# A change to a kernel

A Trainium2 kernel in raw Bass for eight cores. Each change is traced through the code before it is run; then its result is given, and at the end why.

## The inputs

From the reference program:

~~~python
kernel_name = 'mk_early_fusion_embed_d1_tok_img768_r4_5ec75c'
~~~

The reference program's inputs, by name, type and shape, before any split over the cores:

~~~text
x: float32 [32, 3, 96, 96]
x_txt: int32 [32, 128]
mask_BS_i1_0: int32 [32, 128]
L0_tok_gamma: float32 [3840]
L0_tok_beta: float32 [3840]
L0_tok_W: float32 [3840, 192]
L0_tok_b: float32 [192]
L0_txt_emb_word: float32 [8000, 192]
L0_txt_emb_pos: float32 [1024, 192]
L0_txt_emb_ln_s: float32 [192]
L0_txt_emb_ln_b: float32 [192]
L0_txt_Wq: float32 [4, 192, 192]
L0_txt_bq: float32 [4, 192]
L0_txt_Wk: float32 [4, 192, 192]
L0_txt_bk: float32 [4, 192]
L0_txt_Wv: float32 [4, 192, 192]
L0_txt_bv: float32 [4, 192]
L0_txt_Wo: float32 [4, 192, 192]
L0_txt_bo: float32 [4, 192]
L0_txt_ln1_s: float32 [4, 192]
L0_txt_ln1_b: float32 [4, 192]
L0_txt_W1: float32 [4, 192, 768]
L0_txt_b1: float32 [4, 768]
L0_txt_W2: float32 [4, 768, 192]
L0_txt_b2: float32 [4, 192]
L0_txt_ln2_s: float32 [4, 192]
L0_txt_ln2_b: float32 [4, 192]
L0_attn_Wi: float32 [192, 384]
L0_attn_bi: float32 [384]
L0_attn_Wconv: float32 [192, 4]
L0_attn_bconv: float32 [192]
L0_attn_Wdt: float32 [192, 192]
L0_attn_bdt: float32 [192]
L0_attn_WB: float32 [192, 3072]
L0_attn_bB: float32 [3072]
L0_attn_WC: float32 [192, 3072]
L0_attn_bC: float32 [3072]
L0_attn_A_log: float32 [192, 16]
L0_attn_D: float32 [192]
L0_attn_Wo: float32 [192, 192]
L0_attn_bo: float32 [192]
L0_ffn_slot_params: float32 [192, 8, 4]
L0_ffn_scale: float32 []
L0_ffn_W_down: float32 [8, 192, 24]
L0_ffn_b_down: float32 [8, 24]
L0_ffn_W_up: float32 [8, 24, 192]
L0_ffn_b_up: float32 [8, 192]
~~~

## The kernel

This version passes the check below. Parts that the changes do not touch are left out, as marked.

~~~python
from contextlib import ExitStack
import numpy as np
import concourse.bass as bass
from concourse import mybir
ALU = mybir.AluOpType
ACT = mybir.ActivationFunctionType
AX = mybir.AxisListType
F32 = mybir.dt.float32
BF16 = mybir.dt.bfloat16
F16 = mybir.dt.float16
I32 = mybir.dt.int32
P = 128
D = 192
D1 = D - P
NCORES = 8
B_ALL = 32
B = B_ALL // NCORES
S = 128
N_IMG = 36
T = N_IMG + S
L = 4
NH = 12
DH = D // NH
# ... lines 24 to 31 left out
NS = 16
KC = 4
W_SCALE = 64.0
Q_SCALE = DH ** -0.5 / W_SCALE
SLOTS = 32
NE = 8
NP_ = 4
# ... lines 39 to 47 stand in the diff
PASSES = ((0, 0, P), (1, 0, P), (0, 1, P), (2, 2, P), (3, 3, 97))
# ... lines 49 to 61 stand in the diff
        self.low_scale = sb("low_scale", [P, 1])
        self.b2_rows = sb("b2_rows", [P, 2, D])
# ... lines 64 to 67 left out
        self.attn_rows_loaded, self.ffn_rows_loaded = sem("attn_rows"), sem("ffn_rows")
        self.attn_high_done, self.attn_low_done = sem("attn_weights_high"), sem("attn_weights_low")
        self.ffn_high_done, self.ffn_low_done = sem("ffn_weights_high"), sem("ffn_weights_low")
    def load_attn(self, sp, l):
        w, raw = self.io["wqkv"][l], self.qkv_raw
        for dst, src in ((raw[:, 0], w[0:P]), (raw[0:D1, 1], w[P:D]), (raw[D1:P, 1], w[P:D]),
                         (raw[0:D1, 2], w[P:D]), (raw[D1:D1 + 1, 2], w[D:D + 1]), (raw[96:97, 2], w[D:D + 1])):
# ... lines 75 to 81 stand in the diff
    def load_ffn(self, sp, l):
        w, raw = self.io["w1"][l], self.w1_raw
        for dst, src in ((raw[:, 0], w[0:P]), (raw[0:D1, 1], w[P:D]), (raw[D1:P, 1], w[P:D]), (raw[0:D1, 2], w[P:D]),
                         (raw[D1:D1 + 1, 2], w[D:D + 1]), (raw[96:97, 2], w[D:D + 1]),
                         (self.w2_raw[:], self.io["w2"][l].rearrange("(c p) n -> p c n", p=P))):
            sp.dma_start(dst, src).then_inc(self.ffn_loaded, 16)
    def load_ffn_rows(self, sp, l):
        c = l % 2
        for dst, src in ((self.b2_rows[:, c], self.io["b2"][l].partition_broadcast(P)),
                         (self.ln2_s[:, c], self.io["ln2_s"][l].partition_broadcast(P)),
                         (self.ln2_b[:, c], self.io["ln2_b"][l].partition_broadcast(P))):
            sp.dma_start(dst, src).then_inc(self.ffn_rows_loaded, 16)
    def wait_attn_rows(self, engine, l):
        engine.wait_ge(self.attn_rows_loaded, 16 * self.N_ATTN_ROWS * (l + 1))
    def wait_ffn_rows(self, engine, l):
        engine.wait_ge(self.ffn_rows_loaded, 16 * self.N_FFN_ROWS * (l + 1))
    def attn_high(self, act, l):
# ... lines 99 to 102 left out
        scalar.mul(self.qkv_high3[:], self.qkv_raw[:, 2], self.low_scale[:, 0:1]).then_inc(self.attn_high_done, 1)
    def attn_low(self, dve, l):
        dve.wait_ge(self.attn_high_done, l + 1)
        vector = self.nc.vector
        w = self.qkv[:, l % 2]
        vector.scalar_tensor_tensor(w[:, 1], self.qkv_raw[:, 0], W_SCALE, w[:, 0], ALU.mult, ALU.subtract)
        vector.scalar_tensor_tensor(w[:, 3], self.qkv_raw[:, 2], W_SCALE, self.qkv_high3[:], ALU.mult, ALU.subtract).then_inc(self.attn_low_done, 1)
    def first_attn_low(self, pool):
        pool.wait_ge(self.attn_high_done, 1)
        w, raw, gpsimd = self.qkv[:, 0], self.qkv_raw, self.nc.gpsimd
        gpsimd.tensor_scalar(raw[:, 0:3:2], raw[:, 0:3:2], W_SCALE, None, ALU.mult).then_inc(self.attn_scaled, 1)
# ... lines 114 to 116 left out
    def ffn_high(self, act, l, part):
# ... lines 118 to 122 left out
        else:
            scalar.mul(self.w1_high3[:], self.w1_raw[:, 2], self.low_scale[:, 0:1])
            scalar.mul(self.w2[:, l % 2, 0], self.w2_raw[:], W_SCALE).then_inc(self.ffn_high_done, 1)
    def ffn_low(self, dve, l, part):
# ... lines 127 to 131 left out
        else:
            vector.scalar_tensor_tensor(w[:, 1], self.w1_raw[:, 0], W_SCALE, w[:, 0], ALU.mult, ALU.subtract)
            vector.scalar_tensor_tensor(w[:, 3], self.w1_raw[:, 2], W_SCALE, self.w1_high3[:], ALU.mult, ALU.subtract).then_inc(self.ffn_low_done, 1)
class SsmWeights:
    COLUMNS = NS * D // 4
    N_BUF = 2
    N_PIECES = 2 * NS * D // COLUMNS
    N_LOADS = 6
    def __init__(self, nc, sb, sem, io, low_scale):
# ... lines 141 to 147 stand in the diff
    def piece(self, i):
        name, w = (("wB", self.wB), ("wC", self.wC))[i // (self.N_PIECES // 2)]
        c = i % (self.N_PIECES // 2) * self.COLUMNS
        return name, w, slice(c, c + self.COLUMNS)
    def load(self, sp, i):
        name, _, at = self.piece(i)
        w, st = self.io[name][:, at], self.stage[:, i % self.N_BUF]
        if i >= self.N_BUF:
            sp.wait_ge(self.low_done, i - self.N_BUF + 1)
        for dst, src in ((st[:, 0], w[0:P]), (st[0:D1, 1], w[P:D]), (st[D1:P, 1], w[P:D]),
                         (st[0:D1, 2], w[P:D]), (st[D1:D1 + 1, 2], w[D:D + 1]), (st[96:97, 2], w[D:D + 1])):
            sp.dma_start(dst, src).then_inc(self.loaded[i % self.N_BUF], 16)
    def wait_loaded(self, engine, i):
        engine.wait_ge(self.loaded[i % self.N_BUF], 16 * self.N_LOADS * (i // self.N_BUF + 1))
    def make_high(self, act, i):
        _, w, at = self.piece(i)
        self.wait_loaded(act, i)
# ... lines 165 to 187 stand in the diff
def text_encoder(nc, io, sem, H, consts, weights, ssm_weights, small, key_bias, f_h, image_placed):
    ident, ident_bf, half, q_scale = (consts[k] for k in ("ident", "ident_bf", "half", "q_scale"))
    with ExitStack() as ctx:
        def sb(name, shape, dt=F32):
            return ctx.enter_context(nc.sbuf_tensor(name, shape, dt))
        def psum(name, shape, dt=F32):
            return ctx.enter_context(nc.psum_tensor(name, shape, dt))
# ... lines 195 to 202 stand in the diff
        rstd = sb("rstd", [P, 2])
        var_eps = sb("var_eps", [P, 2])
        h_b2 = sb("h_b2", [P, B, D])
        score = psum("txt_scores", [P, 4, 512])
        bank = [score[:, i] for i in range(4)] + [psum(f"txt_bank{i}", [P, 512]) for i in range(4, 8)]
# ... lines 208 to 211 left out
        shift = sb("shift", [P, 4, 3, S], BF16)
        probsT = sb("probsT", [P, 4, 3, S])
# ... lines 214 to 220 stand in the diff
        s_sc, s_max, s_shift, s_scT, s_exp = sem("scores_done"), sem("max_done"), sem("shift_done"), sem("scoresT_done"), sem("exp_done")
        s_q, s_kv = sem("q_done"), sem("kv_done")
        s_kh, s_qh = sem("k_high"), sem("q_high")
        s_qe, s_ke, s_qv = sem("q_copied"), sem("k_copied"), sem("q_valid_done")
        s_pv, s_rd, s_oTe = sem("pv_done"), sem("reciprocal_steps"), sem("oT_done")
        s_wo, s_xadd, s_st, s_stat = sem("wo_done"), sem("attn_added"), sem("attn_bn"), sem("attn_stats")
        s_h, s_pc, s_hb = sem("attn_h_written"), sem("attn_pool_steps"), sem("h_with_b2")
        s_ag, f_ag = sem("attn_aggr"), sem("ffn_aggr")
        f_1, f_g, f_2 = sem("ffn1_done"), sem("gelu_done"), sem("ffn2_done")
        f_c, f_st, f_stat = sem("ffn_added"), sem("ffn_bn"), sem("ffn_stats")
# ... lines 231 to 234 left out
        def attn_nth(g):
            return 2 * B * (g // B) + g % B
# ... lines 237 to 251 stand in the diff
                    sp.wait_ge(s_h, B * (l - 1) + 1)
# ... lines 253 to 274 stand in the diff
            def _(pe):
                def x_transposed(n, u):
                    if n:
                        pe.wait_ge(s_xl, n)
                    nc.tensor.transpose(bank[7][:, 0:S], H[:, u, 0:P], ident[:])
                    nc.tensor.transpose(bank[7][0:D1, S:2 * S], H[:, u, P:D], ident[:]).then_inc(s_xT, 1)
                def attn_x_transposed(g):
                    l, u = divmod(g, B)
                    pe.wait_ge(f_h, g + 1 if l else B)
                    x_transposed(attn_nth(g), u)
                def ffn_x_transposed(w):
                    pe.wait_ge(s_h, w + 1)
                    x_transposed(ffn_nth(w), w % B)
                def project_q(g):
# ... lines 289 to 292 left out
                    if g:
                        pe.wait_ge(s_qe, g)
                        pe.wait_ge(s_xadd, g - u if u < 2 else g - 2)
                    if g and u == 0:
                        pe.wait_ge(f_g, 2 * (g - 2) + 2)
# ... lines 298 to 305 left out
                def project_kv(g):
# ... lines 307 to 309 left out
                    pe.wait_ge(s_xl, attn_nth(g) + 1)
                    pe.wait_ge(weights.attn_low_done, l + 1)
# ... lines 312 to 318 stand in the diff
                                             start=(k == 0), stop=(k == len(PASSES) - 1))
                    for k, (a, b, rows) in enumerate(PASSES):
                        last = nc.tensor.matmul(bank[5][:, 3 * S:4 * S], xT16[0:rows, par, b, :], w_qkv[0:rows, a, 6 * P:7 * P],
                                                start=(k == 0), stop=(k == len(PASSES) - 1))
                    last.then_inc(s_kv, 1)
                def scores(g):
                    u = g % B
                    pe.wait_ge(s_qe, g + 1)
# ... lines 327 to 338 stand in the diff
                                last = nc.tensor.matmul(bank[r][:, i * S:(i + 1) * S], q16[at, g % 2, i, :], k16[at, g % 2, 0, i, :],
                                                        start=False, stop=True, skip_group_check=True)
                        last.then_inc(s_sc, 1)
# ... lines 342 to 351 stand in the diff
                                last = nc.tensor.matmul(bank[r][:, i * S:(i + 1) * S], k16[at, g % 2, part, i, :], q_valid[at, g % 2, i, :],
                                                        start=False, stop=(part == 1), skip_group_check=True)
                    last.then_inc(s_scT, 1)
                def outputs(g):
                    u = g % B
                    pe.wait_ge(s_qh, g + 1)
                    if g:
# ... lines 359 to 376 stand in the diff
                    pe.wait_ge(s_oTe, g + 1)
                    pe.wait_ge(s_qe, min(g + 3, (l + 1) * B))
                    if g:
# ... lines 380 to 387 stand in the diff
                    pe.wait_ge(s_xl, ffn_nth(w) + 1)
                    if u == 0 and chunks[0] == 0:
                        pe.wait_ge(weights.ffn_low_done, l + 1)
# ... lines 391 to 396 stand in the diff
                        out = ffn1_banks(w)[c // 4][:, (c % 4) * S:(c % 4 + 1) * S]
                        for k, (a, b, rows) in enumerate(PASSES):
                            last = nc.tensor.matmul(out, w1[0:rows, a, c * P:(c + 1) * P], xT16[0:rows, w % 2, b, :],
                                                    start=(k == 0), stop=(k == len(PASSES) - 1))
                        if c in (3, NF - 1):
                            last.then_inc(f_1, 1)
# ... lines 403 to 410 stand in the diff
                        if c in (0, 4):
# ... lines 412 to 429 left out
                for l in range(L):
# ... lines 431 to 438 left out
                    for u in range(B):
# ... lines 440 to 452 left out
                        elif u + 1 < B:
                            ffn1(g, (0, 4))
                        else:
                            ffn1(g, (4, NF))
                            ffn1(g + 1)
                        if u + 3 < B:
                            attn_x_transposed(g + u + 3)
                        if u + 1 < B:
# ... lines 461 to 468 stand in the diff
                    if l + 1 < L:
                        attn_x_transposed(g + B)
                    ffn2(g + 2)
                    if l + 1 < L:
# ... lines 473 to 479 left out
            def _(act):
# ... lines 481 to 487 left out
                def x_high(n):
# ... lines 489 to 492 left out
                    nc.scalar.copy(xT16[0:D1, n % 2, 2:4, :],
                                   bank[7][0:D1, S:2 * S].unsqueeze(1).to_broadcast([D1, 2, S])).then_inc(s_xh, 1)
# ... lines 495 to 498 left out
                def high_kv(g):
# ... lines 500 to 504 left out
                    copy_v(g, bank[5], slice(0, 4)).then_inc(s_kh, 1)
                def high_qv(g):
# ... lines 507 to 510 left out
                    copy_v(g, bank[4], slice(4, 6)).then_inc(s_qh, 1)
                def probabilities(g, r0):
                    act.wait_ge(s_scT, 2 * g + r0 // 2 + 1)
                    if g:
                        act.wait_ge(s_pv, g)
                    nc.scalar.activation(probsT[:, r0:r0 + 2].rearrange("p r i s -> p r (i s)"), score[:, r0:r0 + 2, 0:3 * S],
                                         ACT.Exp).then_inc(s_exp, 1)
                def denominators(g):
# ... lines 519 to 527 stand in the diff
                    for k, (lo, hi) in enumerate(GELU_HALVES):
                        act.wait_ge(f_1, 2 * w + k + 1)
                        nc.scalar.activation(fT[:, w % 2, lo:hi], ffn1_banks(w)[k], ACT.Gelu, scale=1.0 / W_SCALE).then_inc(f_g, 1)
                        act.wait_ge(f_g, 2 * w + k + 1)
# ... lines 532 to 537 left out
                for l in range(L):
# ... lines 539 to 547 left out
                    for u in range(B - 1):
# ... lines 549 to 557 left out
                            x_high(attn_nth(g + u + 3))
# ... lines 559 to 566 stand in the diff
                    gelu(g)
                    x_high(ffn_nth(g + 2))
                    gelu(g + 1)
                    gelu(g + 2)
# ... lines 571 to 587 stand in the diff
                    dve.wait_ge(s_xh, n + 1)
                    nc.vector.tensor_tensor(xT16[:, n % 2, 1, :], bank[7][:, 0:S], xT16[:, n % 2, 0, :], ALU.subtract)
                    nc.vector.tensor_tensor(xT16[D1:P, n % 2, 2, :], bank[7][0:D1, S:2 * S], xT16[0:D1, n % 2, 3, :],
                                            ALU.subtract).then_inc(s_xl, 1)
                def low_k(g):
                    dve.wait_ge(s_kh, g + 1)
                    nc.vector.scalar_tensor_tensor(k16[:, g % 2, 1].rearrange("p t s -> p (t s)"), bank[5][:, 0:3 * S], 1.0 / W_SCALE,
# ... lines 595 to 602 left out
                def residual(g):
                    l, u = divmod(g, B)
                    dve.wait_ge(s_wo, g + 1)
                    if u >= 2:
                        dve.wait_ge(s_h, g - 1)
                    elif l:
                        dve.wait_ge(f_h, B + g - 1)
                    nc.vector.tensor_tensor(xres[:, u % 2, :], bank[4][:, 0:D], H[:, u, :], ALU.add).then_inc(s_xadd, 1)
# ... lines 611 to 618 left out
                def residual_stats(g):
# ... lines 620 to 622 left out
                    dve.wait_ge(s_xadd, g + 1)
                    centred(g % 2, g, s_st, s_ag, s_stat, weights.ln1_s[:, l % 2])
                def attention_norm(g):
# ... lines 626 to 628 left out
                    nc.vector.scalar_tensor_tensor(H[:, u, :], xres[:, g % 2, :], rstd[:, g % 2:g % 2 + 1], weights.ln1_b[:, l % 2],
                                                   ALU.mult, ALU.add).then_inc(s_h, 1)
                def ffn_norm(w):
# ... lines 632 to 635 left out
                    nc.vector.scalar_tensor_tensor(H[:, u, :], xres[:, w % 2, :], rstd[:, w % 2:w % 2 + 1], weights.ln2_b[:, l % 2],
                                                   ALU.mult, ALU.add).then_inc(f_h, 1)
                def negative_max(g, r0):
                    dve.wait_ge(s_sc, 2 * g + r0 // 2 + 1)
                    if g:
                        dve.wait_ge(s_shift, 4 * (g - 1) + r0 + 2)
                    nc.vector.tensor_reduce(neg_max[:, r0:r0 + 2, :], score[:, r0:r0 + 2, 0:3 * S].rearrange("p r (i s) -> p r i s", i=3),
                                            AX.X, ALU.max, negate=True).then_inc(s_max, 1)
                def normalise(g):
# ... lines 645 to 652 stand in the diff
                        nc.vector.tensor_tensor(fT16[:, w % 2, 1, lo:hi], fT[:, w % 2, lo:hi], fT16[:, w % 2, 0, lo:hi], ALU.subtract).then_inc(f_fl, 1)
                def ffn_residual(w):
# ... lines 655 to 658 left out
                    if u >= 2:
                        dve.wait_ge(f_h, B + w - 1)
                    else:
                        dve.wait_ge(s_h, w + 3)
                    nc.vector.scalar_tensor_tensor(xres[:, par, :], ffn2_out(w), 1.0 / W_SCALE, h_b2[:, u, :], ALU.mult, ALU.add).then_inc(f_c, 1)
                    dve.wait_ge(f_c, w + 1)
# ... lines 665 to 671 stand in the diff
                nc.vector.memset(ones_v[:], 1.0).then_inc(s_const, 1)
                dve.wait_ge(s_nk, 1)
                nc.vector.tensor_scalar(no_key[:], row_max[:], 0.5 * MASKED, None, ALU.is_le).then_inc(s_nk, 1)
                nc.vector.memset(ssm_weights.stage[:, :, 2], 0.0).then_inc(s_const, 1)
                dve.wait_ge(s_const, 2)
                nc.vector.memset(ones_v[:, DH:2 * DH], 0.0)
# ... lines 678 to 680 left out
                nc.vector.tensor_scalar(pad_row[:, 1:], no_keys[0:1], float(N_PAD), None, ALU.mult).then_inc(s_valid, 1)
# ... lines 682 to 689 left out
                for l in range(L):
# ... lines 691 to 702 left out
                    for u in range(B - 1):
# ... lines 704 to 716 left out
                        if u + 2 < B:
# ... lines 718 to 736 stand in the diff
                    gelu_low(g)
# ... lines 738 to 740 left out
                        small.setup_slots(dve)
# ... lines 742 to 747 stand in the diff
                    ffn_norm(g + 1)
                    if l + 1 < L:
# ... lines 750 to 757 left out
                    if l + 1 < L:
                        halves_q(g + B)
                        gelu_low(g + 3)
                        negative_max(g + B, 0)
# ... lines 762 to 767 stand in the diff
                def attention_rstd(g):
                    par = g % 2
                    pool.wait_ge(s_stat, g + 1)
                    if g % B >= 2:
                        pool.wait_ge(s_h, g - 1)
                    elif g >= B:
                        pool.wait_ge(f_h, B + g - 1)
                    nc.gpsimd.tensor_tensor(rstd[:, par:par + 1], var_eps[:, par:par + 1], half[:], ALU.pow).then_inc(s_pc, 1)
                def ffn_rstd(w):
                    par = w % 2
                    pool.wait_ge(f_stat, w + 1)
                    if w % B >= 2:
                        pool.wait_ge(f_h, B + w - 1)
                    else:
                        pool.wait_ge(s_h, w + 3)
                    nc.gpsimd.tensor_tensor(rstd[:, par:par + 1], var_eps[:, par:par + 1], half[:], ALU.pow).then_inc(f_pc, 1)
                def h_plus_b2(w):
# ... lines 785 to 787 left out
                    pool.wait_ge(s_h, w + 1)
                    nc.gpsimd.tensor_tensor(h_b2[:, u, :], H[:, u, :], weights.b2_rows[:, l % 2], ALU.add).then_inc(s_hb, 1)
                def shifts(g, r0):
                    pool.wait_ge(s_max, 2 * g + r0 // 2 + 1)
                    if g:
                        pool.wait_ge(s_scT, 2 * (g - 1) + r0 // 2 + 1)
                    for r in (r0, r0 + 1):
                        nc.gpsimd.tensor_tensor(shift[:, r], key_bias[:, g % B:g % B + 1, :].to_broadcast([P, 3, S]),
                                                neg_max[:, r].unsqueeze(2).to_broadcast([P, 3, S]), ALU.add).then_inc(s_shift, 1)
# ... lines 797 to 804 left out
                for l in range(L):
# ... lines 806 to 813 left out
                    for u in range(B - 1):
# ... lines 815 to 818 left out
                        if u + 2 < B:
# ... lines 820 to 827 stand in the diff
                    h_plus_b2(g + LAST)
                    for u in range(B - 1):
                        ffn_rstd(g + u)
                    if l + 1 < L:
# ... lines 832 to 834 left out
def text_layout(x):
    def with_bias(w, b):
        return np.concatenate([w, b[:, None, :]], axis=1)
    wq = with_bias(x["L0_txt_Wq"], x["L0_txt_bq"])
    wk = with_bias(x["L0_txt_Wk"], x["L0_txt_bk"])
    wv = with_bias(x["L0_txt_Wv"], x["L0_txt_bv"])
    wq_tiles = np.zeros((L, D + 1, 3 * P), np.float32)
    wk_tiles = np.zeros((L, D + 1, 3 * P), np.float32)
    for r in range(4):
        for i, h in enumerate(HEADS_OF_GROUP[r]):
# ... lines 845 to 855 stand in the diff
        emb_ln_s=x["L0_txt_emb_ln_s"], emb_ln_b=x["L0_txt_emb_ln_b"],
        wqkv=np.concatenate([wq_tiles, wk_tiles, wv], axis=2), wo=wo,
        w1=with_bias(x["L0_txt_W1"], x["L0_txt_b1"]), w2=x["L0_txt_W2"], b2=x["L0_txt_b2"],
# ... lines 859 to 866 left out
def patch_embedding(nc, io, sem, H, H_img, consts, weights, small, key_bias, f_h, s_back):
    ident, half, band, q_scale = consts["ident"], consts["half"], consts["band"], consts["q_scale"]
    R = TOK_ROWS
    with ExitStack() as ctx:
        def sb(name, shape, dt=F32):
            return ctx.enter_context(nc.sbuf_tensor(name, shape, dt, side="right"))
# ... lines 873 to 877 left out
        mult = sb("tok_mult", [P, WF])
# ... lines 879 to 914 left out
        with nc.Block() as block:
            @block.sync
            def _(sp):
# ... lines 918 to 944 left out
            def _(dve):
# ... lines 946 to 1026 left out
            def _(act):
# ... lines 1028 to 1046 left out
            def _(pool):
# ... lines 1048 to 1063 left out
            def _(pe):
# ... lines 1065 to 1097 left out
    mult = np.zeros((3, 18, 18), np.float32)
# ... lines 1099 to 1111 left out
        self.engine, self.semaphore, self.per, self.j, self.n = engine, semaphore, per, j, 0
# ... lines 1113 to 1116 left out
    def wait(self, n=None):
# ... lines 1118 to 1123 left out
        self.nc, self.io = nc, io
# ... lines 1125 to 1133 left out
        self.scale = sb("slot_scale", [P, 1])
# ... lines 1135 to 1140 left out
        io = self.io
        for dst, src in ((self.raw0[:], io["slot_params"][0:P]), (self.raw1[:], io["slot_params"][P:D]),
                         (self.scale[:], io["slot_scale"].partition_broadcast(P)), (self.a_log[:], io["a_log"])):
            sp.dma_start(dst, src).then_inc(self.l_s, 16)
    def load_late(self, sp):
        io = self.io
        for dst, src in ((self.wconv[:], io["wconv"]), (self.wi0[:], io["wi"][0:P]), (self.wi1[:], io["wi"][P:D + 1]),
                         (self.wdt0[:], io["wdt"][0:P]), (self.wdt1[:], io["wdt"][P:D + 1]),
                         (self.wso0[:], io["wso"][0:P]), (self.wso1[:], io["wso"][P:2 * P]), (self.bso[:], io["bso"][0].partition_broadcast(P)),
                         (self.wd0[:], io["wd"][0:P]), (self.wd1[:], io["wd"][P:D + 1]), (self.wu[:], io["wu"])):
# ... lines 1151 to 1183 left out
def ssm_and_slots(nc, io, sem, H, H_img, consts, ssm_weights, small):
# ... lines 1185 to 1188 left out
    with ExitStack() as ctx:
        def sb(name, shape, dt=F32):
            return ctx.enter_context(nc.sbuf_tensor(name, shape, dt))
# ... lines 1192 to 1194 left out
        with ExitStack() as tmp:
# ... lines 1196 to 1234 left out
            with nc.Block() as block:
                @block.tensor
                def _(pe):
                    def one_tile(tile, bank, w0, w1, c0, x0, x1, done):
                        at = slice(c0 + tile * P, c0 + (tile + 1) * P)
# ... lines 1240 to 1272 left out
                        one_tile(tile, pb[6 + tile], wdt0, wdt1, 0, uc[:, 0].rearrange("p s t -> p (s t)"), uc1[:], F["D"])
# ... lines 1274 to 1348 left out
                def _(act):
# ... lines 1350 to 1415 left out
                    def scan_steps(j, first, last_pair):
# ... lines 1417 to 1419 left out
                        for n in range(UNITS):
# ... lines 1421 to 1423 left out
                            nc.scalar.activation(decay[:, n % 2, :, 1:], dt[:, j, segment(n)].rearrange("p (s t) -> p s t", s=2)[:, :, 1:], ACT.Exp,
                                                 scale=a_neg[:, n:n + 1]).then_inc(s_a, 1)
# ... lines 1426 to 1443 left out
                def _(dve):
# ... lines 1445 to 1558 left out
                    def back_softmax(j):
# ... lines 1560 to 1573 left out
                        nc.vector.tensor_tensor(dexp[:, 1, :].rearrange("p (s t) -> p s t", s=2), dview,
                                                dmax[:, 2, :].unsqueeze(2).to_broadcast([SLOTS, 2, T]), ALU.mult).then_inc(K["cd"], 1)
# ... lines 1576 to 1610 left out
                    front_norm_a(0)
# ... lines 1612 to 1619 stand in the diff
                    front_skip(0)
# ... lines 1621 to 1624 left out
                    for piece in (back_yg, back_residual, back_statistics, back_norm, back_normalise, back_max, back_softmax, back_dtok):
                        piece(NPAIR - 1)
                @block.gpsimd
                def _(pool):
# ... lines 1629 to 1671 left out
def slot_experts(nc, io, sem, H, H_img, xt0, xt1, c_all, pb, small):
    with ExitStack() as ctx:
        def sb(name, shape, dt=F32):
            return ctx.enter_context(nc.sbuf_tensor(name, shape, dt))
# ... lines 1676 to 1686 left out
        with nc.Block() as block:
            @block.sync
            def _(sp):
# ... lines 1690 to 1695 left out
            def _(pe):
# ... lines 1697 to 1707 left out
                for b in range(B):
                    at = slice(SLOTS * b, SLOTS * (b + 1))
# ... lines 1710 to 1712 left out
            def _(act):
# ... lines 1714 to 1724 left out
            def _(dve):
# ... lines 1726 to 1739 left out
        return np.concatenate([w, b[None]], axis=0)
# ... lines 1741 to 1767 left out
def build(nc, io):
    with ExitStack() as ctx:
        def sb(name, shape, dt=F32):
            return ctx.enter_context(nc.sbuf_tensor(name, shape, dt))
        def sem(name):
            return ctx.enter_context(nc.semaphore(name))
# ... lines 1774 to 1776 left out
        ident_bf = sb("ident_bf", [P, P], BF16)
# ... lines 1778 to 1780 left out
        half = sb("half", [P, 1])
        consts = dict(ident=ident, ident_bf=ident_bf, ident_h=ident_h, band=band, band_f=band_f, half=half, q_scale=sb("q_scale", [P, 1]))
        key_bias = sb("key_bias", [P, B, S], BF16)
        f_h, image_placed = sem("layer_h_written"), sem("tok_rows_placed")
# ... lines 1785 to 1787 left out
        with ExitStack() as text_ctx:
# ... lines 1789 to 1792 left out
            ssm_weights = SsmWeights(nc, right_sb, sem, io, weights.low_scale)
# ... lines 1794 to 1796 left out
def kernel(**inputs):
# ... lines 1798 to 1805 left out
    io = {}
    shared = {name: np.ascontiguousarray(a) for name, a in shared.items()}
    for name, a in {**shared, **own[0]}.items():
        io[name] = nc.dram_tensor(f"in_{name}", a.shape, mybir.dt.from_np(a.dtype), kind="ExternalInput").ap()
    io["out"] = nc.dram_tensor("out_h", (B, T, D), F32, kind="ExternalOutput").ap()
# ... lines 1811 to 1814 left out
~~~

## The check

Each version is built for the chip and then run in the instruction-level simulator with its race detector on. The run must end, and the outputs must be finite and agree with the reference within bounds. A version can fail by a data race, a semaphore race, a deadlock, NaN or inf, wrong values, a read of memory that it has not written, or a refusal by the build. The simulator fills memory that was never written with NaN and refuses most reads of bytes that still belong to an earlier tile.

## Change 1, to the kernel above

~~~diff
--- before.py
+++ after.py
@@ -39,9 +39,6 @@
 HID = 24
 HEADS_OF_GROUP = [(2, 3, 8), (6, 7, 9), (0, 1, 10), (4, 5, 11)]
 ROW_GROUP = (1, 3, 0, 2)
-PAIR_TILES = ((1, 3, 4), (0, 2, 5))
-HALF_OF_GROUP = (0, 0, 1, 1)
-OD = 96
 def load_table(nc, table):
     nc.scalar.add_instruction(mybir.InstLoadActFuncSet(name=nc.get_next_instruction_name(), act_func_set_id=table, ins=[], outs=[]))
 QKV = 6 * P + D
@@ -49,13 +46,13 @@
 class TextWeights:
     N_ATTN = 6
     N_FFN = 7
-    N_ATTN_ROWS = 3
+    N_ATTN_ROWS = 4
     N_FFN_ROWS = 3
     def __init__(self, nc, sb, sem, io):
         self.nc, self.io = nc, io
         self.qkv_raw, self.qkv = sb("w_qkv_raw", [P, 3, QKV]), sb("w_qkv", [P, 2, 4, QKV], F16)
         self.qkv_high3 = sb("w_qkv_high3", [P, QKV], F16)
-        self.wo = sb("wo", [OD + 1, 2, 2, D])
+        self.wo0, self.wo1 = sb("wo0", [P, 2, D]), sb("wo1", [D1 + 1, 2, D])
         self.w1_raw, self.w2_raw = sb("w1_raw", [P, 3, FF]), sb("w2_raw", [P, NF, D])
         self.w1, self.w2 = sb("w1", [P, 2, 4, FF], F16), sb("w2", [P, 2, 2, NF, D], F16)
         self.w1_high3 = sb("w1_high3", [P, FF], F16)
@@ -75,7 +72,7 @@
             sp.dma_start(dst, src).then_inc(self.attn_loaded, 16)
     def load_attn_rows(self, sp, l):
         c = l % 2
-        for dst, src in ((self.wo[:, c], self.io["wo"][l]),
+        for dst, src in ((self.wo0[:, c], self.io["wo"][l, 0:P]), (self.wo1[:, c], self.io["wo"][l, P:D + 1]),
                          (self.ln1_s[:, c], self.io["ln1_s"][l].partition_broadcast(P)),
                          (self.ln1_b[:, c], self.io["ln1_b"][l].partition_broadcast(P))):
             sp.dma_start(dst, src).then_inc(self.attn_rows_loaded, 16)
@@ -141,7 +138,7 @@
         self.nc, self.io, self.low_scale = nc, io, low_scale
         self.wB, self.wC = (sb(n, [P, 4, NS * D], F16) for n in ("wB", "wC"))
         self.loaded = [sem(f"stage_loaded{i}") for i in range(self.N_BUF)]
-        self.high_done, self.slow_high_done, self.low_done = sem("ssm_weights_high"), sem("ssm_weights_high_pool"), sem("ssm_weights_low")
+        self.high_done, self.low_done = sem("ssm_weights_high"), sem("ssm_weights_low")
     def stage_buffers(self, sb):
         self.stage = sb("stage", [P, self.N_BUF, 3, self.COLUMNS])
         self.high = sb("high", [P, self.N_BUF, self.COLUMNS], F16)
@@ -165,23 +162,9 @@
         self.nc.scalar.mul(w[:, 0, at], self.stage[:, i % self.N_BUF, 0], W_SCALE)
         self.nc.scalar.mul(w[:, 2, at], self.stage[:, i % self.N_BUF, 1], W_SCALE)
         self.nc.scalar.mul(self.high[:, i % self.N_BUF], self.stage[:, i % self.N_BUF, 2], self.low_scale[:, 0:1]).then_inc(self.high_done, 1)
-    def make_high_slowly(self, pool, i, part):
-        _, w, at = self.piece(i)
-        self.wait_loaded(pool, i)
-        st, gpsimd = self.stage[:, i % self.N_BUF], self.nc.gpsimd
-        if part == 0:
-            gpsimd.tensor_scalar(w[:, 0, at], st[:, 0], W_SCALE, None, ALU.mult)
-        elif part == 1:
-            gpsimd.tensor_scalar(w[:, 2, at], st[:, 1], W_SCALE, None, ALU.mult)
-        else:
-            gpsimd.tensor_scalar(self.high[:, i % self.N_BUF], st[:, 2], self.low_scale[:, 0:1], None,
-                                 ALU.mult).then_inc(self.slow_high_done, 1)
     def make_low(self, dve, i):
         _, w, at = self.piece(i)
-        if i % 2 and i + 1 < self.N_PIECES:
-            dve.wait_ge(self.slow_high_done, i // 2 + 1)
-        else:
-            dve.wait_ge(self.high_done, (i + 1) // 2 + 1)
+        dve.wait_ge(self.high_done, i + 1)
         st, vector = self.stage[:, i % self.N_BUF], self.nc.vector
         vector.scalar_tensor_tensor(w[:, 1, at], st[:, 0], W_SCALE, w[:, 0, at], ALU.mult, ALU.subtract)
         vector.scalar_tensor_tensor(w[:, 3, at], st[:, 2], W_SCALE, self.high[:, i % self.N_BUF], ALU.mult, ALU.subtract).then_inc(self.low_done, 1)
@@ -195,8 +178,9 @@
         xT16 = sb("xT16", [P, 2, 4, S], F16)
         v_sb = sb("v_sb", [P, 2, NH // 2, 3 * DH])
         ones_v = sb("ones_v", [P, 3 * DH])
-        oT = sb("oT", [OD + 1, 2, S])
-        r_den = sb("r_den", [OD, 2, S])
+        oT0, oT1 = sb("oT0", [P, S]), sb("oT1", [D1 + 1, S])
+        log_den = sb("log_den", [P, 2, S])
+        r_den0, r_den1 = sb("r_den0", [P, S]), sb("r_den1", [D1, S])
         xres = sb("xres", [P, 2, D])
         stats = sb("stats", [P, 6])
         mv = sb("mv", [P, 2, 2])
@@ -214,7 +198,7 @@
         fT, fT16 = sb("fT", [P, 2, NF * S]), sb("fT16", [P, 2, 2, NF * S], F16)
         row_max, no_key = sb("row_max", [P, B]), sb("no_key", [P, B], BF16)
         valid = sb("valid", [P, B, S], F16)
-        pad_row, ones_row = sb("pad_row", [1, 1 + B, S], BF16), sb("ones_row", [1, OD], BF16)
+        pad_row, ones_row = sb("pad_row", [1, 1 + B, S], BF16), sb("ones_row", [1, P], BF16)
         s_const = sem("txt_constants_set")
         s_nk, s_nkp, s_valid = sem("no_key_steps"), sem("no_key_spread"), sem("valid_done")
         s_xT, s_xh, s_xl = sem("xT_done"), sem("xT_high"), sem("xT_low")
@@ -237,15 +221,17 @@
         def ffn_nth(w):
             return 2 * B * (w // B) + B + w % B
         def ffn1_banks(w):
-            return (bank[5][:], bank[0][:, 0:256]) if w % 2 == 0 else (bank[1], bank[2][:, 0:256])
+            first, second = ((5, 0), (1, 2), (3, 4), (1, 2))[w % B]
+            return bank[first][:, 0:512], bank[second][:, 0:256]
         def ffn2_out(w):
-            return bank[3 if w % B == 1 else 6][:, 0:D]
+            return bank[0 if w % B == 1 else 6][:, 0:D]
         with nc.Block() as block:
             @block.sync
             def _(sp):
-                def load_raw(l):
+                def load_attn(l):
                     sp.wait_ge(weights.attn_low_done, l)
                     weights.load_attn(sp, l)
+                def load_ffn(l):
                     sp.wait_ge(weights.ffn_low_done, l)
                     weights.load_ffn(sp, l)
                 def load_rows(l):
@@ -253,22 +239,20 @@
                     weights.load_attn_rows(sp, l)
                     sp.wait_ge(f_h, B * l + 1)
                     weights.load_ffn_rows(sp, l)
-                load_raw(1)
+                load_attn(1)
+                load_ffn(1)
                 sp.wait_ge(s_const, 2)
                 ssm_weights.load(sp, 0)
                 ssm_weights.load(sp, 1)
                 small.load_late(sp)
-                load_raw(2)
-                load_rows(1)
-                ssm_weights.load(sp, 2)
-                load_rows(2)
-                ssm_weights.load(sp, 3)
-                load_raw(3)
-                ssm_weights.load(sp, 4)
-                load_rows(3)
-                ssm_weights.load(sp, 5)
-                ssm_weights.load(sp, 6)
-                ssm_weights.load(sp, 7)
+                for l in range(1, L):
+                    if l + 1 < L:
+                        load_attn(l + 1)
+                    ssm_weights.load(sp, 2 * l)
+                    load_rows(l)
+                    if l + 1 < L:
+                        load_ffn(l + 1)
+                    ssm_weights.load(sp, 2 * l + 1)
                 small.wait_late(sp)
                 sp.wait_ge(image_placed, 16 * B)
             @block.tensor
@@ -312,7 +296,7 @@
                     if g:
                         pe.wait_ge(s_ke, g)
                     if g and u == 0:
-                        pe.wait_ge(f_g, 2 * (g - 2) + 2)
+                        pe.wait_ge(f_g, 2 * (g - B) + 1)
                     for t in (3, 4, 5):
                         for k, (a, b, rows) in enumerate(PASSES):
                             nc.tensor.matmul(bank[5][:, (t - 3) * S:(t - 2) * S], w_qkv[0:rows, a, t * P:(t + 1) * P], xT16[0:rows, par, b, :],
@@ -327,12 +311,13 @@
                     pe.wait_ge(s_kh, g + 1)
                     if g and u == 0:
                         pe.wait_ge(f_g, 2 * g)
+                        pe.wait_ge(f_c, g - 2)
+                    for r in range(4):
+                        if g and r % 2 == 0:
+                            pe.wait_ge(s_exp, 2 * (g - 1) + r // 2 + 1)
+                        nc.tensor.matmul(bank[r][:, 0:3 * S].rearrange("p (i s) -> p i s", i=3), ident_bf[:],
+                                         key_bias[:, u:u + 1, :].to_broadcast([P, 3, S]), start=True, stop=True)
                     for r0 in (0, 2):
-                        if g:
-                            pe.wait_ge(s_exp, 2 * (g - 1) + r0 // 2 + 1)
-                        for r in (r0, r0 + 1):
-                            nc.tensor.matmul(bank[r][:, 0:3 * S].rearrange("p (i s) -> p i s", i=3), ident_bf[:],
-                                             key_bias[:, u:u + 1, :].to_broadcast([P, 3, S]), start=True, stop=True)
                         for i in range(3):
                             for r in (r0, r0 + 1):
                                 at = slice(32 * ROW_GROUP[r], 32 * ROW_GROUP[r] + 32)
@@ -342,10 +327,12 @@
                 def scores_by_key(g, r0):
                     pe.wait_ge(s_ke, g + 1)
                     pe.wait_ge(s_qv, g + 1)
-                    pe.wait_ge(s_shift, 4 * g + r0 + 2)
+                    for r in (r0, r0 + 1):
+                        pe.wait_ge(s_shift, 4 * g + r + 1)
+                        for i in range(3):
+                            nc.tensor.matmul(bank[r][:, i * S:(i + 1) * S], shift[:, r, i, :], ident_bf[:], start=(i == 0), stop=True,
+                                             skip_group_check=True)
                     for i in range(3):
-                        for r in (r0, r0 + 1):
-                            nc.tensor.matmul(bank[r][:, i * S:(i + 1) * S], shift[:, r, i, :], ident_bf[:], start=True, stop=True)
                         for part in range(2):
                             for r in (r0, r0 + 1):
                                 at = slice(32 * ROW_GROUP[r], 32 * ROW_GROUP[r] + 32)
@@ -359,18 +346,21 @@
                         pe.wait_ge(s_oTe, g)
                     if g and u == 0:
                         pe.wait_ge(f_c, g)
-                    nc.tensor.matmul(bank[6][0:OD, :].rearrange("p (a t s) -> p a t s", a=2, t=2), ones_row[:], pad_row[:, 0:2 + u:1 + u].unsqueeze(2).to_broadcast([1, 2, 2, S]), start=True, stop=True)
-                    for half in range(2):
-                        pe.wait_ge(s_exp, 2 * g + half + 1)
+                    pe.wait_ge(s_exp, 2 * g + 2)
+                    nc.tensor.matmul(bank[6][:].rearrange("p (a t s) -> p a t s", a=2, t=2), ones_row[:],
+                                     pad_row[:, 0:2 + u:1 + u].unsqueeze(2).to_broadcast([1, 2, 2, S]), start=True, stop=True)
+                    for den, tile in ((0, 0), (1, 0), (None, 1)):
                         for odd in range(2):
-                            for den in range(2):
-                                for c, pair in enumerate(PAIR_TILES[half]):
-                                    r = next(r for r in range(4) if 2 * pair + odd in HEADS_OF_GROUP[r])
-                                    i = HEADS_OF_GROUP[r].index(2 * pair + odd)
-                                    at = slice(DH * odd, DH * odd + 2 * DH)
-                                    out = bank[6][32 * c:32 * (c + 1), (2 * den + half) * S:(2 * den + half + 1) * S]
-                                    last = nc.tensor.matmul(out, ones_v[:, at] if den else v_sb[:, g % 2, pair, at], probsT[:, r, i, :],
-                                                            start=False, stop=(odd == 1), skip_group_check=True)
+                            for c in range(4):
+                                pair = c if tile == 0 else 4 + c % 2
+                                sums = den if tile == 0 else c // 2
+                                h = 2 * pair + odd
+                                r = next(r for r in range(4) if h in HEADS_OF_GROUP[r])
+                                i = HEADS_OF_GROUP[r].index(h)
+                                at = slice(DH * odd, DH * odd + 2 * DH)
+                                out = bank[6][32 * c:32 * (c + 1), (2 * sums + tile) * S:(2 * sums + tile + 1) * S]
+                                last = nc.tensor.matmul(out, ones_v[:, at] if sums else v_sb[:, g % 2, pair, at], probsT[:, r, i, :],
+                                                        start=False, stop=(odd == 1), skip_group_check=True)
                     last.then_inc(s_pv, 1)
                 def project_o(g):
                     l, u = divmod(g, B)
@@ -380,8 +370,8 @@
                         pe.wait_ge(s_xadd, g)
                     if u == 0:
                         weights.wait_attn_rows(pe, l)
-                    nc.tensor.matmul(bank[4][:, 0:D], oT[0:OD, 0], weights.wo[0:OD, l % 2, 0], start=True, stop=False)
-                    nc.tensor.matmul(bank[4][:, 0:D], oT[:, 1], weights.wo[:, l % 2, 1], start=False, stop=True).then_inc(s_wo, 1)
+                    nc.tensor.matmul(bank[4][:, 0:D], oT0[:], weights.wo0[:, l % 2], start=True, stop=False)
+                    nc.tensor.matmul(bank[4][:, 0:D], oT1[:], weights.wo1[:, l % 2], start=False, stop=True).then_inc(s_wo, 1)
                 def ffn1(w, chunks=(0, NF)):
                     l, u = divmod(w, B)
                     w1 = weights.w1[:, l % 2]
@@ -391,6 +381,8 @@
                         pe.wait_ge(s_ke, B * (l + 1))
                     elif u < 2:
                         pe.wait_ge(s_exp, 2 * B * (l + 1))
+                    elif u == 2:
+                        pe.wait_ge(s_xadd, B * (l + 1))
                     else:
                         pe.wait_ge(f_g, 2 * (w - 2) + 2)
                     for c in range(*chunks):
@@ -403,8 +395,10 @@
                 def ffn2(w):
                     l, u = divmod(w, B)
                     w2 = weights.w2[:, l % 2]
-                    if u < 2:
+                    if u == 0:
                         pe.wait_ge(s_oTe, B * (l + 1))
+                    elif u == 1:
+                        pe.wait_ge(f_g, 2 * w)
                     else:
                         pe.wait_ge(f_c, w - (u == 2))
                     for c in range(NF):
@@ -461,8 +455,8 @@
                             scores_by_key(g + u + 1, 2)
                         project_o(g + u)
                     ffn_x_transposed(g + 2)
+                    ffn1(g + 2)
                     ffn2(g)
-                    ffn1(g + 2)
                     ffn_x_transposed(g + 3)
                     ffn2(g + 1)
                     ffn1(g + 3)
@@ -519,9 +513,11 @@
                     act.wait_ge(s_pv, g + 1)
                     if g:
                         act.wait_ge(s_oTe, g)
-                    nc.scalar.activation(r_den[:].rearrange("p t s -> p (t s)"), bank[6][0:OD, 2 * S:4 * S], ACT.Ln).then_inc(s_rd, 1)
+                    nc.scalar.activation(log_den[:, 0], bank[6][:, 2 * S:3 * S], ACT.Ln)
+                    nc.scalar.activation(log_den[D1:P, 1], bank[6][D1:P, 3 * S:4 * S], ACT.Ln).then_inc(s_rd, 1)
                     act.wait_ge(s_rd, 2 * g + 1)
-                    nc.scalar.activation(r_den[:], r_den[:], ACT.Exp, scale=-1.0).then_inc(s_rd, 1)
+                    nc.scalar.activation(r_den0[:], log_den[:, 0], ACT.Exp, scale=-1.0)
+                    nc.scalar.activation(r_den1[:], log_den[D1:P, 1], ACT.Exp, scale=-1.0).then_inc(s_rd, 1)
                 def gelu(w):
                     if w >= 2:
                         act.wait_ge(f_2, w - 1)
@@ -559,8 +555,8 @@
                         probabilities(g + u + 1, 2)
                         if u == 1 and l + 1 < L:
                             weights.attn_high(act, l + 1)
-                        if u == 2 and l:
-                            ssm_weights.make_high(act, 2 * l - 2)
+                        if u == 2:
+                            ssm_weights.make_high(act, 2 * l)
                     x_high(ffn_nth(g + 1))
                     denominators(g + LAST)
                     load_table(nc, GELU_SET)
@@ -571,17 +567,16 @@
                     x_high(ffn_nth(g + 3))
                     if l + 1 < L:
                         weights.ffn_high(act, l + 1, 0)
-                    else:
-                        ssm_weights.make_high(act, 2 * L - 2)
                     gelu(g + 3)
+                    if l + 1 == L:
+                        ssm_weights.make_high(act, 2 * l + 1)
                     if l + 1 < L:
                         x_high(attn_nth(g + B))
                         high_kv(g + B)
                         x_high(attn_nth(g + B + 1))
                         high_qv(g + B)
                         weights.ffn_high(act, l + 1, 1)
-                    else:
-                        ssm_weights.make_high(act, 2 * L - 1)
+                        ssm_weights.make_high(act, 2 * l + 1)
             @block.vector
             def _(dve):
                 def x_low(n):
@@ -645,8 +640,8 @@
                     dve.wait_ge(s_rd, 2 * g + 2)
                     if g:
                         dve.wait_ge(s_wo, g)
-                    nc.vector.tensor_tensor(oT[0:OD].rearrange("p t s -> p (t s)"), bank[6][0:OD, 0:2 * S],
-                                            r_den[:].rearrange("p t s -> p (t s)"), ALU.mult).then_inc(s_oTe, 1)
+                    nc.vector.tensor_tensor(oT0[:], bank[6][:, 0:S], r_den0[:], ALU.mult)
+                    nc.vector.tensor_tensor(oT1[0:D1], bank[6][0:D1, S:2 * S], r_den1[:], ALU.mult).then_inc(s_oTe, 1)
                 def gelu_low(w):
                     for k, (lo, hi) in enumerate(GELU_HALVES):
                         dve.wait_ge(f_fh, 2 * w + k + 1)
@@ -665,7 +660,7 @@
                     centred(par, w, f_st, f_ag, f_stat, weights.ln2_s[:, l % 2])
                 nc.vector.tensor_reduce(row_max[:], key_bias[:], AX.X, ALU.max).then_inc(s_nk, 1)
                 nc.vector.memset(xT16[:, :, 3], 1.0)
-                nc.vector.memset(oT[:], 1.0)
+                nc.vector.memset(oT1[:], 1.0)
                 nc.vector.memset(ones_row[:], 1.0)
                 nc.vector.memset(pad_row[:], 0.0)
                 nc.vector.memset(v_sb[:], 0.0)
@@ -718,19 +713,15 @@
                             halves_q(g + u + 2)
                         if u + 3 < B:
                             x_low(attn_nth(g + u + 3))
-                        if u == 0 and l >= 2:
-                            ssm_weights.make_low(dve, 2 * l - 3)
+                        if u == 0 and l:
+                            ssm_weights.make_low(dve, 2 * l - 1)
+                        if u == 2 and l + 1 < L:
+                            weights.attn_low(dve, l + 1)
                     residual(g + LAST - 1)
                     residual_stats(g + LAST - 1)
                     x_low(ffn_nth(g + 1))
                     normalise(g + LAST)
                     attention_norm(g + LAST - 1)
-                    if l + 1 < L:
-                        weights.attn_low(dve, l + 1)
-                    if l:
-                        ssm_weights.make_low(dve, 2 * l - 2)
-                        if l == L - 1:
-                            ssm_weights.make_low(dve, 2 * l - 1)
                     residual(g + LAST)
                     residual_stats(g + LAST)
                     weights.wait_ffn_rows(dve, l)
@@ -742,6 +733,7 @@
                     ffn_residual(g)
                     gelu_low(g + 1)
                     ffn_norm(g)
+                    ssm_weights.make_low(dve, 2 * l)
                     x_low(ffn_nth(g + 3))
                     ffn_residual(g + 1)
                     gelu_low(g + 2)
@@ -762,6 +754,7 @@
                         negative_max(g + B, 2)
                     else:
                         ffn_residual(g + 3)
+                        ssm_weights.make_low(dve, 2 * l + 1)
                         ffn_norm(g + 3)
             @block.gpsimd
             def _(pool):
@@ -820,8 +813,6 @@
                             valid_q(g + u + 2)
                         if u:
                             h_plus_b2(g + u - 1)
-                        if l:
-                            ssm_weights.make_high_slowly(pool, 2 * l - 1, u)
                     attention_rstd(g + LAST - 1)
                     h_plus_b2(g + LAST - 1)
                     attention_rstd(g + LAST)
@@ -845,11 +836,7 @@
             for a in (i * P + 32 * ROW_GROUP[r], i * P + 32 * ROW_GROUP[r] + DH):
                 wq_tiles[:, :, a:a + DH] = wq[:, :, DH * h:DH * h + DH]
                 wk_tiles[:, :, a:a + DH] = wk[:, :, DH * h:DH * h + DH]
-    wo = np.zeros((L, OD + 1, 2, D), np.float32)
-    for t, pairs in enumerate(PAIR_TILES):
-        for c, pair in enumerate(pairs):
-            wo[:, 32 * c:32 * (c + 1), t] = x["L0_txt_Wo"][:, 32 * pair:32 * (pair + 1)]
-    wo[:, OD, 1] = x["L0_txt_bo"]
+    wo = with_bias(x["L0_txt_Wo"], x["L0_txt_bo"])
     return dict(
         q_scale=np.where(np.arange(P) % 32 < DH, 0.0, Q_SCALE).astype(np.float32)[:, None],
         emb=x["L0_txt_emb_word"], pos=x["L0_txt_emb_pos"][:S],
@@ -1612,8 +1599,6 @@
                     nc.vector.memset(xT1[:], 1.0)
                     nc.vector.memset(u_pad[:], 0.0).then_inc(s_set, 1)
                     front_norm_b(0)
-                    for piece in range(ssm_weights.N_PIECES - 2, ssm_weights.N_PIECES):
-                        ssm_weights.make_low(dve, piece)
                     dve.wait_ge(s_set, 2)
                     for k in range(KC):
                         front_conv(0, k)
~~~

### Trace

1. Hunks in order.
- The constants `PAIR_TILES`, `HALF_OF_GROUP`, `OD` go.
- `N_ATTN_ROWS` 3 to 4; `wo` becomes `wo0` [128,2,192] and `wo1` [65,2,192], loaded by two DMAs.
- `slow_high_done` and `make_high_slowly` go; `make_low` waits `high_done >= i+1`.
- `oT`, `r_den` become `oT0`, `oT1`, `log_den`, `r_den0`, `r_den1`; `ones_row` is [1,128].
- `ffn1_banks` by u: (5,0),(1,2),(3,4),(1,2); `ffn2_out` is bank 0 for u=1, otherwise 6.
- SP: the load order is rewritten.
- `project_kv`: `f_g` threshold lowered. `scores`: all four bias matmuls first, plus an `f_c` wait.
- `scores_by_key`: three shift matmuls per bank, `start=(i == 0)`, wait per r.
- `outputs`, `project_o`, `denominators`, `normalise`: new tile layout.
- `ffn1` and `ffn2` waits; `ffn1(g+2)` moves ahead of `ffn2(g)`.
- ACT, DVE, Pool: places of `make_high`, `make_low`, `attn_low`; `wo` host layout plain.

2. Row loads. The tuple holds wo0, wo1, ln1_s, ln1_b: four DMAs, 64 per layer, which matches `16 * N_ATTN_ROWS * (l+1)`. Slot l%2 was last read in layer l-2, and `sp.wait_ge(s_h, B * (l - 1) + 1)` proves layer l-1 is under way. `wo[l, P:D+1]` has 65 rows, fitting `wo1`. Closed.

3. SSM piece order. `N_PIECES` = 2*16*192/768 = 8. ACT runs high 0 and 1 in layer 0, 2 and 3 in layer 1, 4 and 5, then 6 and 7. DVE runs low 0 in layer 0; 1 and 2 in layer 1; 3 and 4; 5, 6 and 7. Both rise by one, so `high_done >= i+1` names exactly piece i. Reuse of `stage` and `high` slot i%2: load(i) waits `low_done >= i-1`, that is low(i-2), and high(i) waits that load. No Pool writer is left. Closed.

4. Can SP deadlock? Layer 0's `make_high(0)` needs load(0), now needed a layer earlier, behind `load_ffn(1)` with `ffn_low_done >= 1`. Where `ffn_low(0)` sits is left out. However, ACT reaches `make_high(0)` only after `probabilities(g+3, 2)`, which needs `scores_by_key(g+3, 2)` on PE, issued after `ffn1(g, (0, 4))`, which itself waits `ffn_low_done >= 1`. So that wait is already met independently.
Layer 1: `load_attn(2)` needs `attn_low_done >= 2` (layer 0, u=2); load(2) needs low(0) (layer 0 tail); rows(1) need `f_h >= 5` (layer 0); `load_ffn(2)` needs `ffn_low(1)`; load(3) needs low(1), layer 1 u=0, whose high(1) ends layer 0. Layer 2: `load_attn(3)` needs the layer 1 attn_low; load(4) needs low(2); rows(2) need `f_h >= 9`; load(5) needs low(3), layer 2 u=0. Layer 3: load(6) needs low(4), rows(3) `f_h >= 13`, load(7) low(5). Each consumer comes later than its producer. Closed.

5. `attn_low(l+1)` at DVE u=2 needs `attn_high(l+1)` from ACT u=1, whose load is satisfied in step 4. It writes slot (l+1)%2, last read by layer l-1 projections, long since consumed by DVE. Closed.

6. FFN banks within a layer. `ffn1` u=0 in 5 and 0 and u=1 in 1 and 2 keep `s_ke` and `s_exp` waits. u=2 writes 3 and 4: bank 4's last reader is `residual(g+3)`, covered by `s_xadd >= B*(l+1)`; bank 3's exp reads were waited on by u=1 earlier in the same queue. u=3 rewrites 1 and 2 after `f_g >= 2*(w-2)+2`, both gelu halves of u=1.
`ffn2` u=1 writes bank 0 after `f_g >= 2*w`, so gelu u=0 has left it. u=2 writes 6 after `f_c >= w-1`, the u=0 residual; u=3 after `f_c >= w`. No bank shares two engines unordered.

7. Bank hand-over to the next layer, taking g=4. `project_kv(4)` writes bank 5 after `f_g >= 1`, the first half of gelu(0), the sole user of bank 5. `project_q(4)` writes bank 4 after `f_g >= 6`, which includes both halves of gelu(2), the reader of bank 4. `scores(4)` waits `f_g >= 8`, freeing 0, 1, 2, 3 from gelus, and `f_c >= 2`, meaning `ffn_residual(1)` has read bank 0. The added wait covers that read.

8. Does moving `ffn1(g+2)` before `ffn2(g)` close a cycle? It needs `s_xadd` of `residual(g+3)`, whose `project_o(g+3)` is already issued, and `x_low(ffn g+2)`. That call is not printed. The x steps rise by n: `x_low` of g+1 is printed before, of g+3 after `ffn_norm(g)`, and from `ffn_residual(g)` on every line up to it is printed. So g+2 lies in the omitted lines before `ffn_residual(g)`, the first DVE line that needs `ffn2(g)`. ACT runs `x_high(ffn g+2)` after `gelu(g)` only; gelu(g+2)'s `f_2 >= w-1` is met by `ffn2(g)`, which follows without needing it. No cycle.

9. `scores`: r=0 waits `s_exp >= 2g-1`, r=2 waits 2g. Could waiting for both before the first `s_sc` stall? Exp (g-1, half 2) follows `scores_by_key(g-1, 2)`, issued earlier on PE, and the earlier wait was inside the same function. The omitted DVE/ACT order shows no printed dependence of that exp on `s_sc` of g. Each bank's `start=True` covers 3*S columns of its own bank; later matmuls add.

10. `scores_by_key`: does `start` only at i=0 lose sums? The Trainium skill's PSUM page says a first_mm clears bits for the whole bank, and a write without it overwrites where the bit is clear. So i=1 and i=2 overwrite stale scores, setting bits, and the part matmuls then add. Nothing reopens the bank. The wait `s_shift >= 4g+r+1` matches one increment per r; increments come from Pool alone, FIFO on each core. DVE reads of both banks ended before the first shift, through `s_max`.

11. `outputs`. The pad matmul fills all 512 columns of 128 partitions. Tile 0: c=0..3 put pairs 0..3 at partitions 32c, columns 0 (values) and 2S (sums). Tile 1: c=0,1 put values of pairs 4,5 at partitions 0..63, columns S; c=2,3 put their sums at 64..127, columns 3S. Start 96 is a legal column tile. Both odds add, with zero halves from `at`.

12. `denominators`: Ln reads 2S:3S on all partitions and 3S:4S on 64..127, exactly the sums. Exp writes `r_den1` 0..63 from `log_den` 64..127; the unwritten half of `log_den` is never read. ACT is strict FIFO and waits `s_rd >= 2g+1`, counting two increments per g as before. `s_oTe >= g` guards the previous `r_den` readers. `normalise` multiplies matching partitions; `s_wo >= g` guards oT. Row 64 of `oT1` stays 1 from the memset and meets the bias row 64 of `wo1`. Rows 32*pair follow head order, so the plain `wo` is right.

13. Build. Weights keep 3072 bytes, oT 1024; r_den grows 1024 to 2048, `ones_row` by 64 bytes. The total cannot be formed. The removed names have no printed use left. Partition starts are 0 or 64, and two-input DVE operands do not start in different SBUF quadrants.

14. No fault was found. The riskiest new access is `ffn1` of u=2 in banks 3 and 4, closed by `s_xadd >= B*(l+1)` before and `f_g >= 2*(g-2)+2` in `project_q` after; next is bank 0 for `ffn2`, closed by `f_c >= g-2`. Residual risk lies in omitted lines and the extra kilobyte. A pass is forecast.

Verdict before the run: it passes the check (chance of passing: 90 in 100).

### Result

The version passed the check.

## Why change 1 passed

A near version failed with a semaphore race:

~~~text
SemaphoreRace: PE (I-872) waits for semaphore $111 attn_rows >= 64, which can be met by SP (I-84) (incremented it to 16), SP (I-85) (incremented it to 32), SP (I-86) (incremented it to 48), SP (I-87) (incremented it to 64) and also by SP (I-444) (incremented it to 80), SP (I-445) (incremented it to 96), SP (I-446) (incremented it to 112), SP (I-447) (incremented it to 128): on hardware the wait may pass after either.
~~~

From that version to this one:

~~~diff
--- before.py
+++ after.py
@@ -236,8 +236,7 @@
                     weights.load_ffn(sp, l)
                 def load_rows(l):
-                    if l >= 2:
-                        sp.wait_ge(s_h, B * (l - 1))
+                    sp.wait_ge(s_h, B * (l - 1) + 1)
                     weights.load_attn_rows(sp, l)
-                    sp.wait_ge(f_h, B * l)
+                    sp.wait_ge(f_h, B * l + 1)
                     weights.load_ffn_rows(sp, l)
                 load_attn(1)
@@ -246,14 +245,13 @@
                 ssm_weights.load(sp, 0)
                 ssm_weights.load(sp, 1)
-                load_rows(1)
                 small.load_late(sp)
-                for l in range(2, L):
-                    load_attn(l)
-                    ssm_weights.load(sp, 2 * l - 2)
-                    load_ffn(l)
+                for l in range(1, L):
+                    if l + 1 < L:
+                        load_attn(l + 1)
+                    ssm_weights.load(sp, 2 * l)
                     load_rows(l)
-                    ssm_weights.load(sp, 2 * l - 1)
-                ssm_weights.load(sp, 2 * L - 2)
-                ssm_weights.load(sp, 2 * L - 1)
+                    if l + 1 < L:
+                        load_ffn(l + 1)
+                    ssm_weights.load(sp, 2 * l + 1)
                 small.wait_late(sp)
                 sp.wait_ge(image_placed, 16 * B)
~~~

The likeliest place to break was `attn_rows`: one semaphore counts every layer's row loads, now four DMAs, 64 per layer. The rule behind the message is that a later group's increments must be ordered after the wait or after the increments that the wait counts.

In the near version `load_rows(1)` came right after `ssm_weights.load(sp, 1)`, with no `s_h` wait for l = 1. I-444 to I-447 could therefore take the count to 80, 96, 112 and 128 while PE (I-872) still waited for the 64 of I-84 to I-87.

Here `sp.wait_ge(s_h, B * (l - 1) + 1)` asks for 1 at l = 1. That count comes from `attention_norm(0)`, which follows `residual(0)` and its `s_wo` wait, hence `project_o(0)` and the PE wait before it. At l = 2 it asks for 5, past `project_o(4)`, which waits for 128. The near version's 4 stopped at layer 0; that it would race there too was not run.

`f_h` begins with `B` counts, so `B * l + 1` = 5 needs `ffn_norm(0)`, after `wait_ffn_rows(dve, 0)`; 4 did not.

The new position protects l = 1 as well: `ssm_weights.load(sp, 2)` waits for `make_low(dve, 0)`, which runs after `ffn_norm(g)` in layer 0.

On a chip. No chip run of this version is shown, and a pass in the simulator leaves that open.

The trace in hindsight. The forecast was right. Its base is the bank hand-overs of steps 6 and 7 and the producer order of steps 3 and 4; recounted, 8 pieces, `f_g` 1, 6 and 8 and `f_c` 2 agree.

Step 2 quoted the deciding `s_h` line but used it only for slot reuse ("proves layer l-1 is under way"); it never asked whether layer l's increments could meet layer l-1's wait, though that line closes it.

Step 13 is false at "Partition starts are 0 or 64": the `outputs` matmuls start at 0, 32, 64 and 96, as step 11 says.

Steps 4, 8 and 9 rest partly on left-out lines: the place of `ffn_low(0)`, `x_low` of g+2, and the ACT and DVE order. The pass settles those doubts and the space doubt for build and simulator.

To carry over. When a change moves loads that share one counting semaphore across layers, check that each later group's issue waits for something that follows the earlier group's consumer wait or all of the increments which that wait counts, separately from whether the buffer slot is free.
